# Expert-weight split rescheduled across tiles: new chunk table rows, split order on the scalar engine, and a two-part split on the vector engine

A Trainium2 kernel in raw Bass, reviewed for correctness before it was run.

## The reference

~~~python
import numpy as np
import jax
import jax.numpy as jnp
def _softmax(x, axis=-1):
    return jax.nn.softmax(x, axis=axis)
def _gelu(x):
    return jax.nn.gelu(x, approximate=True)
def _silu(x):
    return jax.nn.silu(x)
def _sigmoid(x):
    return jax.nn.sigmoid(x)
def _layernorm(x, axis=-1, eps=1e-05):
    m = jnp.mean(x, axis=axis, keepdims=True)
    v = jnp.var(x, axis=axis, keepdims=True)
    return (x - m) / jnp.sqrt(v + eps)
def _scatter_add(tgt, idx, src, axis=0):
    return tgt.at[idx].add(src)
def _segment_sum(src, seg, n):
    return jax.ops.segment_sum(src, seg, n)
kernel_name = 'mk_xattn_ffn_d1_seqx_r4_0881f4'
def setup_inputs(seed: int=0):
    np.random.seed(seed)
    _w = jnp.asarray
    def _rec_inputs():
        import jax
        import jax.numpy as jnp
        _rk = jax.random.key(seed)
        x = 0.5 + 0.2887 * jax.random.normal(jax.random.fold_in(_rk, 1), (4, 512, 512), jnp.float32)
        _lenS = 512 - jax.random.randint(jax.random.fold_in(_rk, 7), (4,), 0, max(1, 512 // 4) + 1, jnp.int32)
        _lenS2 = 512 - jax.random.randint(jax.random.fold_in(_rk, 8), (4,), 0, max(1, 512 // 4) + 1, jnp.int32)
        _ctx_512P = jax.random.normal(jax.random.fold_in(_rk, 11), (4, 16, 128), jnp.float32)
        _ctx_512c = jax.random.dirichlet(jax.random.fold_in(_rk, 511), 0.3 * jnp.ones((16,), jnp.float32), (4, 512))
        _ctx_512t = jnp.einsum('bsk,bkd->bsd', _ctx_512c, _ctx_512P)
        _ctx_512t = _ctx_512t * jax.lax.rsqrt(jnp.mean(jnp.square(_ctx_512t)) + 1e-12) * 0.953939
        ctx_512 = -0.000392918 + 0.999932 * (_ctx_512t + 0.3 * jax.random.normal(jax.random.fold_in(_rk, 611), (4, 512, 128), jnp.float32))
        return (x, ctx_512)
    x, ctx_512 = _rec_inputs()
    def _L0_xattn_setup():
        import jax, jax.numpy as jnp
        import numpy as np
        B, N, D = (16, 512, 128)
        H = 4
        TOP_K_RATIO = 0.3
        key = jax.random.key(seed)
        k1, k2, k3, k4 = jax.random.split(key, 4)
        h = jax.random.normal(k1, (B, N, D), dtype=jnp.float32)
        adj_raw = jax.random.uniform(k2, (B, N, N), dtype=jnp.float32)
        lim = 1.0 / np.sqrt(D)
        Wq = jax.random.uniform(k3, (D, D), minval=-lim, maxval=lim, dtype=jnp.float32)
        Wk = jax.random.uniform(k4, (D, D), minval=-lim, maxval=lim, dtype=jnp.float32)
        gamma_raw = jnp.float32(-0.85)
        return {'h': h, 'adj_raw': adj_raw, 'Wq': Wq, 'Wk': Wk, 'gamma_raw': gamma_raw}
    _L0_xattn_all = _L0_xattn_setup()
    _L0_xattn_in = {k: v for k, v in _L0_xattn_all.items() if k in ('Wq', 'Wk', 'gamma_raw')}
    del _L0_xattn_all
    def _L0_ffn_setup():
        import jax, jax.numpy as jnp
        import numpy as np
        ALPHA = 1.702
        LIMIT = 7.0
        TOP_K = 4
        B, S, H = (1, 256, 512)
        E, D = (16, 512)
        key = jax.random.key(seed)
        ks = jax.random.split(key, 7)
        s = 0.02
        return {'hidden_states': jax.random.normal(ks[0], (B, S, H), dtype=jnp.float32), 'router_weight': jax.random.normal(ks[1], (E, H), dtype=jnp.float32) * s, 'router_bias': jax.random.normal(ks[2], (E,), dtype=jnp.float32) * s, 'gate_up_proj': jax.random.normal(ks[3], (E, H, 2 * D), dtype=jnp.float32) * s, 'gate_up_proj_bias': jax.random.normal(ks[4], (E, 2 * D), dtype=jnp.float32) * s, 'down_proj': jax.random.normal(ks[5], (E, D, H), dtype=jnp.float32) * s, 'down_proj_bias': jax.random.normal(ks[6], (E, H), dtype=jnp.float32) * s}
    _L0_ffn_all = _L0_ffn_setup()
    _L0_ffn_in = {k: v for k, v in _L0_ffn_all.items() if k in ('router_weight', 'router_bias', 'gate_up_proj', 'gate_up_proj_bias', 'down_proj', 'down_proj_bias')}
    del _L0_ffn_all
    return {'x': x, 'ctx_512': ctx_512, 'L0_xattn_Wq': _L0_xattn_in['Wq'], 'L0_xattn_Wk': _L0_xattn_in['Wk'], 'L0_xattn_gamma_raw': _L0_xattn_in['gamma_raw'], 'L0_ffn_router_weight': _L0_ffn_in['router_weight'], 'L0_ffn_router_bias': _L0_ffn_in['router_bias'], 'L0_ffn_gate_up_proj': _L0_ffn_in['gate_up_proj'], 'L0_ffn_gate_up_proj_bias': _L0_ffn_in['gate_up_proj_bias'], 'L0_ffn_down_proj': _L0_ffn_in['down_proj'], 'L0_ffn_down_proj_bias': _L0_ffn_in['down_proj_bias']}
def reference(x, ctx_512, L0_xattn_Wq, L0_xattn_Wk, L0_xattn_gamma_raw, L0_ffn_router_weight, L0_ffn_router_bias, L0_ffn_gate_up_proj, L0_ffn_gate_up_proj_bias, L0_ffn_down_proj, L0_ffn_down_proj_bias):
    import jax
    import jax.numpy as jnp
    def _L0_xattn_ref(h, adj_raw, Wq, Wk, gamma_raw):
        import jax, jax.numpy as jnp
        import numpy as np
        B, N, D = (16, 512, 128)
        H = 4
        TOP_K_RATIO = 0.3
        b, n, dm = h.shape
        d = dm // H
        Q = (h @ Wq.T).reshape(b, n, H, d).transpose(0, 2, 1, 3)
        K = (h @ Wk.T).reshape(b, n, H, d).transpose(0, 2, 1, 3)
        sim = jnp.einsum('bhnd,bhmd->bnm', Q, K) / (jnp.sqrt(jnp.float32(d)) * H)
        k = max(1, int(n * TOP_K_RATIO))
        topk_vals = jax.lax.top_k(sim, k)[0]
        threshold = topk_vals[:, :, -1:]
        sparse_mask = (sim >= threshold).astype(sim.dtype)
        A_learned = jax.nn.sigmoid(sim) * sparse_mask
        A_learned = (A_learned + jnp.swapaxes(A_learned, -1, -2)) * 0.5
        gamma = jax.nn.sigmoid(gamma_raw)
        return (1.0 - gamma) * adj_raw + gamma * A_learned
    def _L0_ffn_ref(hidden_states, router_weight, router_bias, gate_up_proj, gate_up_proj_bias, down_proj, down_proj_bias):
        import jax, jax.numpy as jnp
        import numpy as np
        ALPHA = 1.702
        LIMIT = 7.0
        TOP_K = 4
        B, S, H = (1, 256, 512)
        E, D = (16, 512)
        batch, seq, hdim = hidden_states.shape
        x = hidden_states.reshape(-1, hdim)
        T = x.shape[0]
        logits = x @ router_weight.T + router_bias
        top_val, top_idx = jax.lax.top_k(logits, TOP_K)
        top_val = jax.nn.softmax(top_val, axis=-1)
        router_scores = jnp.zeros_like(logits).at[jnp.arange(T)[:, None], top_idx].set(top_val)
        gate_up = jnp.einsum('th,ehd->etd', x, gate_up_proj) + gate_up_proj_bias[:, None, :]
        gate = gate_up[..., ::2]
        up = gate_up[..., 1::2]
        gate = jnp.minimum(gate, LIMIT)
        up = jnp.clip(up, -LIMIT, LIMIT)
        glu = gate * jax.nn.sigmoid(gate * ALPHA)
        out = jnp.einsum('etd,edh->eth', (up + 1.0) * glu, down_proj) + down_proj_bias[:, None, :]
        out = out * router_scores.T[:, :, None]
        out = out.sum(axis=0)
        return out.reshape(batch, seq, hdim)
    x = x + _L0_xattn_ref(ctx_512, _layernorm(x, axis=-1), L0_xattn_Wq, L0_xattn_Wk, L0_xattn_gamma_raw)
    x = x + _L0_ffn_ref(_layernorm(x, axis=-1), L0_ffn_router_weight, L0_ffn_router_bias, L0_ffn_gate_up_proj, L0_ffn_gate_up_proj_bias, L0_ffn_down_proj, L0_ffn_down_proj_bias)
    return x
_drawn_inputs = setup_inputs
def setup_inputs(seed=0):
    import zlib
    import numpy as np
    out = dict(_drawn_inputs(seed))
    spreads = {}
    factors = {'L0_ffn_router_bias': 6.067,
     'L0_ffn_gate_up_proj_bias': 8.0,
     'L0_ffn_down_proj_bias': 6.205}
    for name, (base, spread) in spreads.items():
        noise = np.random.default_rng([zlib.crc32(name.encode()), seed]).standard_normal(out[name].shape)
        drawn = base * np.exp(spread * noise) if base else spread * noise
        out[name] = jnp.asarray(drawn.astype(out[name].dtype))
    for name, factor in factors.items():
        out[name] = (out[name] * factor).astype(out[name].dtype)
    return out
~~~

## The kernel before

This version passed the check below.

Parts that the change does not touch are left out, as marked.

~~~python
import concourse.bass as bass
from concourse import mybir
from contextlib import ExitStack
P = 128
NB, N, H = 4, 512, 512
C = 128
HEADS = 4
E, TOP_K, D = 16, 4, 512
RT = N // P
NT = NB * RT
TOKENS = NB * N
HC = H // P
KEEP = max(1, int(N * 0.3))
SIM_SCALE = 1.0 / ((C // HEADS) ** 0.5 * HEADS)
ALPHA, LIMIT = 1.702, 7.0
EPS = 1e-5
NEG = -3.0e38
GAINS = (0.8, 0.7, 0.6, 0.5, 0.4, 0.3)
QUANTILE, DENSITY = 0.54, 0.345
AIM = KEEP - 4.5
BIG = 2.0 ** 100
UNROLL = 4
TILES = -(-(TOKENS * TOP_K // P + E - 1) // UNROLL) * UNROLL
SLOTS = E * TOKENS
GU = 2 * D
WIDE = GU + H
TABLE = TILES + 4
LAPS = TILES // UNROLL
AT_ONCE = 2
def xattn_moe_kernel(nc, x, ctx_in, wq, wk, gamma_raw, rw, rb, gup, gupb, dwn, dwnb, out):
    f32r = mybir.dt.float32r
    fp32, u32, i32 = mybir.dt.float32, mybir.dt.uint32, mybir.dt.int32
    ALU = mybir.AluOpType
    ACT = mybir.ActivationFunctionType
    AX = mybir.AxisListType
# ... lines 36 to 40 left out
    xn_d = nc.dram_tensor("xn_rows", [TOKENS + P, H], fp32, kind="Internal").ap()
    acc_d = nc.dram_tensor("acc_rows", [TOKENS + P, H], fp32, kind="Internal").ap()
    slot_d = nc.dram_tensor("slot_rows", [SLOTS + P, 2], u32, kind="Internal").ap()
    ctx = ExitStack()
    with ctx:
        def sb(name, shape, dt=fp32):
            return ctx.enter_context(nc.sbuf_tensor(name, shape, dt))
        def sem(name):
            return ctx.enter_context(nc.semaphore(name))
        banks = [ctx.enter_context(nc.psum_tensor(f"bank{i}", [P, 512], fp32)) for i in range(2)]
        bank67 = [ctx.enter_context(nc.psum_tensor(f"bank{i}", [P, 512], fp32)) for i in range(2, 4)]
        psG = [ctx.enter_context(nc.psum_tensor(f"gate_up_ps{i}", [P, GU], fp32)) for i in range(2)]
        ps_q, ps_k = banks
        ps_s = bank67
        ps_t = [psG[0][:, 0:512], psG[0][:, 512:1024]]
        ps_bd = psG[1][:, 0:512]
        ps_m = psG[1][:, 512:1024]
        ps_logit = ps_m[:, 0:RT * E]
        ps_rank = ps_m[:, 64:64 + RT * E]
        ps_rw = ps_m[:, 128:128 + HC * E]
        ps_ok = ps_m[:, 256:256 + RT]
        ps_scT = ps_t[0][0:E, :]
        ps_x, ps_h = banks
        ps_y = bank67
        raw_w = sb("raw_w", [P, HC, WIDE])
        raw_b = sb("raw_b", [P, HC, GU // HC])
        bgu = sb("bgu", [P, 2, GU])
        gslot = sb("gslot", [P, UNROLL, 2], u32)
        aslot = sb("aslot", [P, UNROLL, 2], u32)
        ident = sb("ident", [P, P])
        tile_tab = sb("tile_tab", [1, 9, TABLE], i32)
        laps_tab = sb("laps_tab", [1, 1], i32)
        slot_i = sb("slot_i", [P, NT * TOP_K], u32)
        payload = sb("payload", [P, NT * TOP_K, 2], u32)
        at = -(-nc.sbuf_base // 64) * 64
        half_bytes = 2 * HC * WIDE * 4
        w = nc.alloc_sbuf_tensor_at("w", [P, 2, 2, HC, WIDE], f32r, offset=at)
        even_half = sb("even_half", [P, half_bytes // 4 + 16])
        free = [at + 2 * half_bytes]
        def tile_sb(name, shape, dt=fp32):
            n = 4
            for d in shape[1:]:
                n *= d
            t = nc.alloc_sbuf_tensor_at(name, shape, dt, offset=free[0])
            free[0] += -(-n // 64) * 64
            return t
        xg = tile_sb("xg", [P, UNROLL, H])
        xh, xl = tile_sb("xh", [P, 2, H], f32r), tile_sb("xl", [P, 2, H], f32r)
        gu = tile_sb("gu", [P, GU])
        gc, uc = tile_sb("gc", [P, D]), tile_sb("uc", [P, D])
        sg, h1 = tile_sb("sg", [P, D]), tile_sb("h1", [P, D])
        hb = tile_sb("hb", [P, 2, D])
        hh, hl = tile_sb("hh", [P, 2, D], f32r), tile_sb("hl", [P, 2, D], f32r)
        yb = tile_sb("yb", [P, 2, H])
        x_sb = sb("x_sb", [P, NT, H])
# ... lines 96 to 98 left out
        rw_sb = sb("rw_sb", [E, H])
        rwT = sb("rwT", [P, HC * E])
        rb_sb = sb("rb_sb", [P, E])
        bd_sb = sb("bd_sb", [E, H])
# ... lines 103 to 105 left out
        slot0_e = sb("slot0_e", [P, E])
        token_id = sb("token_id", [P, NT], i32)
        gam = sb("gam", [P, 4])
        eps_c = sb("eps_c", [P, 1])
# ... lines 110 to 120 left out
        okf = sb("okf", [P, 1])
        oki = sb("oki", [P, 1], i32)
        guess = sb("guess", [P, RT])
        nguess = sb("nguess", [P, 2, RT])
# ... lines 125 to 131 left out
        A = sb("A", [P, RT, N])
        pads = (SLOTS + P) // P
        pad_i = A[:, 0, 0:pads].bitcast(i32)
        pad_rows = A[:].rearrange("p r n -> p (r n)")[:, N:N + 2 * pads].bitcast(i32).rearrange("p (a t) -> p a t", t=2)
        zero_rows = A[:, 3, :]
        x1 = sb("x1", [P, RT, N])
# ... lines 138 to 148 left out
        ek = sb("ek", [P, RT, TOP_K])
        dl = sb("dl", [P, RT, TOP_K])
        ex = sb("ex", [P, RT, TOP_K])
        den = sb("den", [P, RT])
        score = sb("score", [P, RT, TOP_K])
        hot = sb("hot", [P, RT, TOP_K, E])
        hotv = sb("hotv", [P, RT, TOP_K, E])
        onehot = sb("onehot", [P, RT, E])
        before = sb("before", [P, NT + 1, E])
        dense = sb("dense", [P, RT, E])
        denseT = sb("denseT", [E, RT * P])
        pos = sb("pos", [P, RT, E])
        posk = sb("posk", [P, RT, TOP_K])
        base_out = x1
        cnt = sb("cnt", [1, E])
        jtab = sb("jtab", [1, E])
        til = sb("til", [1, E])
        cum = sb("cum", [1, 2, E])
        ttab = sb("ttab", [1, TABLE])
        alt = sb("alt", [1, E])
        flat_a, flat_x = A[0:1].rearrange("p r n -> p (r n)"), xn2T[0:1].rearrange("p r n -> p (r n)")
        cmp_t = flat_a[:, 0:TABLE * E].rearrange("p (t e) -> p t e", e=E)
        tf = flat_a[:, TABLE * E:TABLE * (E + 8)].rearrange("p (w t) -> p w t", w=8)
        cmp_w = flat_x[:, 0:TABLE * E].rearrange("p (t e) -> p t e", e=E)
        ncmp = flat_x[:, TABLE * E:TABLE * E + E * E].rearrange("p (t e) -> p t e", e=E)
        lapj = sb("lapj", [1, LAPS])
        S = {}
        for name in ("const_in", "ctx_in_s", "bias_in", "pad_out", "pool_c", "dve_c", "wT_ps", "wT_done", "gam_done",
                     "ctxT_ps", "ctxT_done", "q_ps", "k_ps", "qk_done", "s_ps", "s_done", "sig_done",
                     "a_done", "at_ps", "x1_done", "var1", "sd1", "aff1", "base_done", "var2", "sd2", "aff2",
                     "xn2_done", "xn2_out", "xt_ps", "xt_done", "logit_ps", "dl_done", "ex_done", "hot_done",
                     "rank_ps", "dense_done", "scT_ps", "scT_done", "bd_ps", "bo_done", "acc_out", "slots_done",
                     "payload_done", "scat", "chain", "cnt_ps", "table_done", "guess_done", "counted", "moved", "ok_done", "ok_ps",
                     "raw_in", "hi_done", "lo_done", "xT_ps", "xh_done", "xl_done", "gu_ps", "gu_read", "gc_done", "sg_done",
                     "h_done", "hT_ps", "hh_done", "hl_done", "y_ps", "y_done", "added",
                     "fin", "all_added", "achain", "pchain", "turn"):
            S[name] = sem(name)
        x_in = [sem(f"x_in{b}") for b in range(NB)]
        gslot_in = [sem(f"gslot_in{k}") for k in range(UNROLL)]
        aslot_in = [sem(f"aslot_in{k}") for k in range(UNROLL)]
        gathered = [sem(f"gathered{k}") for k in range(UNROLL)]
        def known(T, below=1):
            return isinstance(T, int) and T < below
        def entry(eng, row, T, lo, hi):
            cell = tile_tab[0:1, row, T:T + 1] if isinstance(T, int) else tile_tab[0:1, row, bass.ds(T, 1)]
            return eng.value_load(cell, min_val=lo, max_val=hi)
        def final_lap(eng):
            return eng.value_load(laps_tab[0:1, 0:1], min_val=TOKENS * TOP_K // P // UNROLL - 1, max_val=LAPS - 1)
        def slot_count(T, k):
# ... lines 198 to 200 left out
        def _(sp):
# ... lines 202 to 214 left out
            def load_expert(e):
                gate_up, down, bias = (gup_v[e], dwn_v[e], gupb[e:e + 1, :]) if isinstance(e, int) else (
                    gup_v[bass.ds(e, 1)].rearrange("a p c d -> p (a c) d"),
                    dwn_v[bass.ds(e, 1)].rearrange("a p c d -> p (a c) d"), gupb[bass.ds(e, 1), :])
                sp.dma_start(raw_w[:, :, 0:GU], gate_up).then_inc(S["raw_in"], 16)
                sp.dma_start(raw_w[:, :, GU:WIDE], down).then_inc(S["raw_in"], 16)
                sp.dma_start(raw_b[:].rearrange("p c d -> p (c d)"), bias.broadcast_to([P, GU])).then_inc(S["raw_in"], 16)
            load_expert(0)
            for b in range(NB):
# ... lines 224 to 227 left out
                sp.dma_start(acc_d[rows, :].rearrange("(r p) h -> p r h", p=P), base_out[:]).then_inc(S["acc_out"], 16)
            with sp.Fori(1, E) as e:
                sp.wait_ge(S["lo_done"], HC * e)
                load_expert(e)
            sp.wait_ge(S["all_added"], 1)
# ... lines 233 to 235 left out
        def _(pool):
# ... lines 237 to 250 left out
            pool.iota(jtab[:], pattern=[[P, E]], base=0, channel_multiplier=0, **kw).then_inc(c, 1)
            pool.iota(ttab[:], pattern=[[1, TABLE]], base=0, channel_multiplier=0, **kw).then_inc(c, 1)
            pool.memset(alt[:], -1.0).then_inc(c, 1)
            pool.iota(lapj[:], pattern=[[UNROLL, LAPS]], base=0, channel_multiplier=0, **kw).then_inc(c, 1)
# ... lines 255 to 263 left out
            def scatter(batches, count):
                for k in range(scattered[0], min(scattered[0] + count, batches * RT * TOP_K)):
                    if k == 0:
                        pool.wait_ge(S["pad_out"], 48)
                    if k % (RT * TOP_K) == 0:
                        pool.wait_ge(S["payload_done"], k // (RT * TOP_K) + 1)
                    pool.indirect_dma_start(slot_d, bass.IndirectOffsetOnAxis(slot_i[:, k:k + 1], 0),
                                            payload[:, k, :], None).then_inc(S["scat"], 16)
                    scattered[0] += 1
            for b in range(NB):
                for it, gain in enumerate(GAINS):
                    for h in range(2):
                        rr = slice(2 * h, 2 * h + 2)
                        pool.wait_ge(S["counted"], RT * (len(GAINS) * b + it) + 2 * h + 2)
                        link(pool.tensor_scalar(step_u[:, h, 0:2], signs[:, b % 2, rr], float(N - 2 * AIM),
                                                -gain / 2, ALU.add, ALU.mult))
                        link(pool.tensor_tensor(step_u[:, h, 2:4], step_u[:, h, 0:2], slope[:, b % 2, rr], ALU.mult))
# ... lines 281 to 284 left out
                pool.wait_ge(S["raw_in"], 48)
                pool.tensor_copy(w[:, 0, 0, b, :], raw_w[:, b, :]).then_inc(S["hi_done"], 1)
                pool.tensor_copy(bgu[:, 0, b * (GU // HC):(b + 1) * (GU // HC)], raw_b[:, b, :])
                pool.wait_ge(S["hi_done"], b + 1)
                pool.tensor_tensor(w[:, 0, 1, b, :], raw_w[:, b, :], w[:, 0, 0, b, :].bitcast(fp32),
                                   ALU.subtract).then_inc(S["lo_done"], 1)
            scatter(NB, NT * TOP_K)
            pool.wait_ge(S["scat"], 16 * NT * TOP_K)
# ... lines 293 to 295 left out
            def gather(T, k):
# ... lines 297 to 299 left out
                pool.sem_inc(S["turn"], 1)
                pool.indirect_dma_start(xg[:, k, :], None, xn_d,
                                        bass.IndirectOffsetOnAxis(gslot[:, k, 0:1], 0)).then_inc(gathered[k], 16)
            def add(T, k):
                pool.wait_ge(S["y_done"], T + 1)
                if not known(T):
                    pool.wait_ge(S["added"], 16 * T)
                pool.sem_inc(S["turn"], 1)
                pool.indirect_dma_start(acc_d, bass.IndirectOffsetOnAxis(aslot[:, k, 0:1], 0),
                                        yb[:, k % 2, :], None, compute_op=ALU.add).then_inc(S["added"], 16)
            def step(T, k):
                gather(T + 2, (k + 2) % UNROLL)
# ... lines 312 to 317 left out
            for T in range(UNROLL):
                step(T, T)
            with pool.Fori(1, final + 1) as lap:
                for k in range(UNROLL):
                    step(UNROLL * lap + k, k)
# ... lines 323 to 331 left out
        def _(act):
# ... lines 333 to 417 left out
            act.wait_ge(S["cnt_ps"], 1)
            def load_slots(T, k, buf, done, off=None):
                off = entry(act, 0, T, 0, SLOTS) if off is None else off
                act.dma_start(buf[:, k, :], slot_d[bass.ds(off, P), :]).then_inc(done[k], 16)
            def high_x(T, k):
                act.wait_ge(S["xT_ps"], T + 1)
# ... lines 424 to 434 left out
                    act.wait_ge(S["h_done"], T)
                nc.scalar.activation(sg[:], gc[:], ACT.Sigmoid, scale=ALPHA).then_inc(S["sg_done"], 1)
            def scale_y(T, k):
                act.wait_ge(aslot_in[k], slot_count(T, k))
                act.wait_ge(S["y_ps"], T + 2)
                if not known(T, 2):
                    act.wait_ge(S["added"], 16 * (T - 1))
                nc.scalar.mul(yb[:, k % 2, :], ps_y[k % 2][:],
                              aslot[:, k, 1:2].bitcast(fp32)).then_inc(S["y_done"], 1)
            def split_high(T, k):
                some, first, end = entry(act, 5, T, 0, 1), entry(act, 3, T, 0, HC - 1), entry(act, 4, T, 0, HC)
                buf, got, freed = entry(act, 6, T, 0, 1), entry(act, 7, T, 1, 48 * E), entry(act, 8, T, 1, TABLE)
                with act.If(some):
                    with act.Fori(first, end) as c:
                        act.wait_ge(S["raw_in"], got)
                        act.wait_ge(S["y_ps"], freed)
                        nc.scalar.copy(w[:, bass.ds(buf, 1), 0, bass.ds(c, 1), :].rearrange("p a c d -> p (a c d)"),
                                       raw_w[:, bass.ds(c, 1), :].rearrange("p c d -> p (c d)")).then_inc(S["hi_done"], 1)
            def step(T, k):
                load_slots(T + 3, (k + 3) % UNROLL, gslot, gslot_in)
                off = entry(act, 0, T + 1, 0, SLOTS)
                if not known(T):
                    high_h(T - 1, (k - 1) % UNROLL)
                high_x(T + 1, (k + 1) % UNROLL)
                sigmoid(T, k)
                split_high(T, k)
                if not known(T):
                    scale_y(T - 1, (k - 1) % UNROLL)
                if not known(T, 3):
                    act.wait_ge(S["added"], 16 * (T - 2))
                load_slots(T + 1, (k + 1) % UNROLL, aslot, aslot_in, off)
            final = final_lap(act)
            for T in range(3):
                load_slots(T, T, gslot, gslot_in)
            load_slots(0, 0, aslot, aslot_in)
            high_x(0, 0)
            for T in range(UNROLL):
                step(T, T)
            with act.Fori(1, final + 1) as lap:
                for k in range(UNROLL):
                    step(UNROLL * lap + k, k)
            high_h(UNROLL * final + (UNROLL - 1), UNROLL - 1)
            scale_y(UNROLL * final + (UNROLL - 1), UNROLL - 1)
        @block.tensor
        def _(pe):
            T_ = nc.tensor.transpose
            pe.wait_ge(S["pool_c"], 5)
            pe.wait_ge(S["const_in"], 96)
            T_(ps_k[:, 0:P], wq_sb[:], ident[:])
            T_(ps_k[:, P:2 * P], wk_sb[:], ident[:])
            for c in range(HC):
                last = T_(ps_rw[:, c * E:(c + 1) * E], rw_sb[:, c * P:(c + 1) * P], ident[0:E, 0:E])
            last.then_inc(S["wT_ps"], 1)
# ... lines 488 to 507 left out
            for b in range(NB):
# ... lines 509 to 523 left out
                for r in range(RT):
                    i = RT * b + r
                    pe.wait_ge(S["xn2_done"], i + 1)
                    if i >= 2:
                        pe.wait_ge(S["xt_done"], i - 1)
                    for c in range(HC):
                        last = T_(ps_t[r % 2][:, c * P:(c + 1) * P], xn2[:, r, c * P:(c + 1) * P], ident[:])
                    last.then_inc(S["xt_ps"], 1)
# ... lines 532 to 534 left out
                for r in range(RT):
                    for c in range(HC):
                        last = nc.tensor.matmul(ps_logit[:, r * E:(r + 1) * E], xn2T[:, r, c * P:(c + 1) * P],
                                                rwT[:, c * E:(c + 1) * E], start=(c == 0), stop=(c == HC - 1))
                last.then_inc(S["logit_ps"], 1)
                pe.wait_ge(S["hot_done"], b + 1)
# ... lines 541 to 560 left out
            def tr_x(T, k):
                pe.wait_ge(gathered[k], slot_count(T, k))
                if not known(T):
                    pe.wait_ge(S["xl_done"], T)
                for c in range(HC):
                    last = T_(ps_x[:, c * P:(c + 1) * P], xg[:, k, c * P:(c + 1) * P], ident[:])
                last.then_inc(S["xT_ps"], 1)
            def tr_h(T, k):
                pe.wait_ge(S["h_done"], T + 1)
                if not known(T):
                    pe.wait_ge(S["hl_done"], T)
                for c in range(HC):
                    last = T_(ps_h[:, c * P:(c + 1) * P], hb[:, k % 2, c * P:(c + 1) * P], ident[:])
                last.then_inc(S["hT_ps"], 1)
            def product(out_ps, high, low, buf, cols):
                n_mm = 3 * HC
                m = 0
                for c in range(HC):
                    rows = slice(c * P, (c + 1) * P)
                    for lhs, part in ((high, 0), (high, 1), (low, 0)):
                        last = nc.tensor.matmul(out_ps, lhs[:, rows],
                                                w[:, bass.ds(buf, 1), part, c, cols].rearrange("p a d -> p (a d)"),
                                                start=(m == 0), stop=(m == n_mm - 1))
                        m += 1
                return last
            def gate_up(T, k, half, buf):
                cols = slice(half * 512, (half + 1) * 512)
                last = product(psG[k % 2][:, cols], xh[:, k % 2, :], xl[:, k % 2, :], buf, cols)
                if half:
                    last.then_inc(S["gu_ps"], 1)
            def down(T, k, buf):
                pe.wait_ge(S["hl_done"], T + 1)
                if not known(T, 2):
                    pe.wait_ge(S["y_done"], T - 1)
                product(ps_y[k % 2][:], hh[:, k % 2, :], hl[:, k % 2, :], buf, slice(GU, WIDE)).then_inc(S["y_ps"], 1)
            def step(T, k):
                buf, need = entry(pe, 1, T, 0, 1), entry(pe, 2, T, HC, HC * E)
                pe.wait_ge(S["lo_done"], need)
                pe.wait_ge(S["xl_done"], T + 1)
                if not known(T, 2):
                    pe.wait_ge(S["gu_read"], T - 1)
                gate_up(T, k, 0, buf)
                if not known(T):
                    tr_h(T - 1, (k - 1) % UNROLL)
                tr_x(T + 1, (k + 1) % UNROLL)
                gate_up(T, k, 1, buf)
                if not known(T):
                    down(T - 1, (k - 1) % UNROLL, entry(pe, 1, T - 1, 0, 1))
            final = final_lap(pe)
            tr_x(0, 0)
            for T in range(UNROLL):
                step(T, T)
            with pe.Fori(1, final + 1) as lap:
                for k in range(UNROLL):
                    step(UNROLL * lap + k, k)
            last_tile = UNROLL * final + (UNROLL - 1)
            buf = entry(pe, 1, last_tile, 0, 1)
            tr_h(last_tile, UNROLL - 1)
            down(last_tile, UNROLL - 1, buf)
        @block.vector
        def _(dve):
            n = [0]
            V = nc.vector
# ... lines 624 to 648 left out
            def prepare(b):
# ... lines 650 to 663 left out
                dve.wait_ge(S["sd1"], b + 1)
                send(V.tensor_scalar(slope[:, b % 2, :], sd1[:, 0, :], 1.0 / (N * DENSITY), None, ALU.mult))
                V.scalar_tensor_tensor(out=nguess[:, b % 2, :], in0=sd1[:, 0, :], scalar=-QUANTILE, in1=mv1[:, 0, :, 0],
                                       op0=ALU.mult, op1=ALU.subtract).then_inc(S["guess_done"], 1)
                link(V.reciprocal(rs[:], sd1[:, 1, :]))
                link(V.tensor_scalar(rs[:], rs[:], gam[:, 3:4], None, ALU.mult))
                link(V.tensor_tensor(b1[:], mv1[:, 1, :, 0], rs[:], ALU.mult))
                link(V.tensor_scalar(b1[:], b1[:], -1.0, None, ALU.mult))
                V.tensor_scalar(s1[:], rs[:], 1.0, None, ALU.add).then_inc(S["aff1"], 1)
            def thresholds(b):
                dve.wait_ge(S["moved"], 2 * len(GAINS) * (b + 1))
                link(V.tensor_scalar(guess[:], nguess[:, b % 2, :], -1.0, None, ALU.mult))
                for r in range(RT):
                    link(V.scalar_tensor_tensor(out=marks[:], in0=sim[:, b % 2, r, :], scalar=guess[:, r:r + 1],
                                                in1=minus_big[:].broadcast_to([P, N]), op0=ALU.is_ge, op1=ALU.mult,
                                                accum_out=above[:, r:r + 1]))
                    link(V.tensor_tensor(work[:], marks[:], sim[:, b % 2, r, :], ALU.add))
                    link(V.max(top8[:, r, :], work[:]))
                link(V.tensor_scalar(above[:], above[:], 1.0 / BIG, float(KEEP - 1), ALU.mult, ALU.add))
                link(V.tensor_tensor(pick[:], iota8[:].unsqueeze(1).broadcast_to([P, RT, 8]),
                                     above[:].unsqueeze(2).broadcast_to([P, RT, 8]), ALU.is_equal))
# ... lines 685 to 689 left out
                link(V.tensor_reduce(okf[:], ps_ok, AX.X, ALU.add))
                link(V.tensor_scalar(oki[:], okf[:], float(P * RT), None, ALU.is_lt))
                failed = dve.value_load(oki[0:1, 0:1], min_val=0, max_val=1)
                with dve.If(failed):
                    for r in range(RT):
                        V.tensor_copy(work[:], sim[:, b % 2, r, :])
                        dve.drain()
                        with dve.Fori(0, (KEEP - 1) // 8):
                            V.max(top8[:, r, :], work[:])
                            dve.drain()
                            V.match_replace(work[:], top8[:, r, :], work[:], NEG)
                            dve.drain()
                        V.max(top8[:, r, :], work[:])
                        dve.drain()
                        V.tensor_copy(thr[:, r:r + 1], top8[:, r, (KEEP - 1) % 8:(KEEP - 1) % 8 + 1])
                        dve.drain()
            prepare(0)
            for b in range(NB):
# ... lines 708 to 739 left out
                link(V.tensor_tensor(b2[:], mv[:, :, 0], r2[:], ALU.mult))
                V.tensor_scalar(b2[:], b2[:], -1.0, None, ALU.mult).then_inc(S["aff2"], 1)
                dve.wait_ge(S["logit_ps"], b + 1)
                link(V.tensor_tensor(logit[:], ps_logit.rearrange("p (r e) -> p r e", e=E),
                                     rb_sb[:].unsqueeze(1).broadcast_to([P, RT, E]), ALU.add))
                for r in range(RT):
                    link(V.max(best[:, r, :], logit[:, r, :]))
                    link(V.max_index(best_i[:, r, :], best[:, r, :], logit[:, r, :]))
                V.tensor_tensor(dl[:], best[:, :, 0:TOP_K], best[:, :, 0:1].broadcast_to([P, RT, TOP_K]),
                                ALU.subtract).then_inc(S["dl_done"], 1)
                link(V.tensor_copy(ek[:], best_i[:, :, 0:TOP_K]))
                link(V.tensor_tensor(hot[:].rearrange("p r k e -> p (r k) e"),
# ... lines 752 to 788 left out
            link(V.tensor_reduce(til[:], ncmp, AX.X, ALU.add))
            link(V.tensor_scalar(til[:], til[:], 1.0, None, ALU.max))
            link(V.tensor_copy(cum[:, 0, :], til[:]))
            src = 0
            for s in (1, 2, 4, 8):
                link(V.tensor_tensor(cum[:, 1 - src, s:E], cum[:, src, s:E], cum[:, src, 0:E - s], ALU.add))
                link(V.tensor_copy(cum[:, 1 - src, 0:s], cum[:, src, 0:s]))
                src = 1 - src
            link(V.tensor_scalar(lapj[:], lapj[:], cum[:, src, E - 1:E], None, ALU.is_lt))
            link(V.tensor_reduce(tf[:, 0, 0:1], lapj[:], AX.X, ALU.add))
            link(V.tensor_scalar(laps_tab[:], tf[:, 0, 0:1], -1.0, None, ALU.add))
            link(V.tensor_tensor(cmp_t, ttab[:].unsqueeze(2).broadcast_to([1, TABLE, E]),
                                 cum[:, src, :].unsqueeze(1).broadcast_to([1, TABLE, E]), ALU.is_ge))
            link(V.tensor_reduce(tf[:, 0, :], cmp_t, AX.X, ALU.add))
            link(V.tensor_tensor(cmp_w, cmp_t, til[:].unsqueeze(1).broadcast_to([1, TABLE, E]), ALU.mult))
            link(V.tensor_reduce(tf[:, 1, :], cmp_w, AX.X, ALU.add))
            link(V.tensor_tensor(cmp_w, cmp_t, alt[:].unsqueeze(1).broadcast_to([1, TABLE, E]), ALU.mult))
            link(V.tensor_reduce(tf[:, 2, :], cmp_w, AX.X, ALU.add))
            link(V.tensor_tensor(tf[:, 3, :], ttab[:], tf[:, 1, :], ALU.subtract))
            link(V.tensor_scalar(tf[:, 3, :], tf[:, 3, :], float(P), None, ALU.mult))
            link(V.scalar_tensor_tensor(out=tf[:, 3, :], in0=tf[:, 0, :], scalar=float(TOKENS), in1=tf[:, 3, :],
                                        op0=ALU.mult, op1=ALU.add))
            link(V.tensor_scalar(tf[:, 3, :], tf[:, 3, :], float(SLOTS), None, ALU.min))
            tabs = lambda row: tf[:, row, 0:TABLE - 1]
            link(V.tensor_tensor(tabs(4), tf[:, 0, 1:TABLE], tabs(0), ALU.subtract))
            link(V.tensor_scalar(tabs(4), tabs(4), float(HC), None, ALU.mult))
            link(V.tensor_tensor(tabs(5), ttab[:, 0:TABLE - 1], tabs(1), ALU.subtract))
            link(V.tensor_scalar(tabs(5), tabs(5), float(AT_ONCE), None, ALU.mult))
            link(V.tensor_scalar(tabs(6), tabs(5), float(AT_ONCE), float(HC), ALU.add, ALU.min))
            link(V.tensor_tensor(tabs(6), tabs(6), tabs(4), ALU.max))
            link(V.tensor_scalar(tabs(5), tabs(5), float(HC), None, ALU.min))
            link(V.tensor_tensor(tabs(7), tabs(6), tabs(5), ALU.is_gt))
            link(V.tensor_scalar(tabs(4), tabs(0), float(E - 1), None, ALU.is_lt))
            link(V.tensor_tensor(tabs(7), tabs(7), tabs(4), ALU.mult))
            link(V.tensor_scalar(tabs(5), tabs(5), float(HC - 1), None, ALU.min))
            ints = lambda row: tile_tab[:, row, 0:TABLE - 1]
            link(V.tensor_copy(ints(0), tabs(3)))
            link(V.tensor_scalar(ints(8), tabs(1), 1.0, None, ALU.add))
            link(V.tensor_copy(ints(1), tabs(2)))
            link(V.tensor_scalar(tabs(0), tabs(0), float(E - 1), None, ALU.min))
            link(V.tensor_scalar(ints(2), tabs(0), 1.0, float(HC), ALU.add, ALU.mult))
            link(V.tensor_copy(ints(3), tabs(5)))
            link(V.tensor_copy(ints(4), tabs(6)))
            link(V.tensor_copy(ints(5), tabs(7)))
            link(V.tensor_scalar(ints(6), tabs(2), -1.0, 1.0, ALU.mult, ALU.add))
            link(V.tensor_scalar(tabs(0), tabs(0), 2.0, 48.0, ALU.add, ALU.mult))
            V.tensor_scalar(ints(7), tabs(0), float(48 * E), None, ALU.min).then_inc(S["table_done"], 1)
            dve.wait_ge(S["table_done"], 1)
            dve.wait_ge(S["slots_done"], 1)
            dve.wait_ge(S["acc_out"], 16 * NB)
            dve.wait_ge(S["xn2_out"], 16 * NB)
            c0 = n[0]
            def low_x(T, k):
                dve.wait_ge(S["xh_done"], T + 1)
                V.tensor_tensor(xl[:, k % 2, :], ps_x[:], xh[:, k % 2, :].bitcast(fp32),
                                ALU.subtract).then_inc(S["xl_done"], 1)
            def low_h(T, k):
                dve.wait_ge(S["hh_done"], T + 1)
                V.tensor_tensor(hl[:, k % 2, :], ps_h[:], hh[:, k % 2, :].bitcast(fp32),
                                ALU.subtract).then_inc(S["hl_done"], 1)
            def gate(T, k, buf):
                dve.wait_ge(S["gu_ps"], T + 1)
                V.tensor_tensor(gu[:], psG[k % 2][:], bgu[:, bass.ds(buf, 1), :].rearrange("p a d -> p (a d)"),
                                ALU.add).then_inc(S["gu_read"], 1)
                dve.wait_ge(S["gu_read"], T + 1)
                gv = gu[:].rearrange("p (d t) -> p t d", t=2)
                V.tensor_scalar(gc[:], gv[:, 0, :], LIMIT, None, ALU.min).then_inc(S["gc_done"], 1)
                V.tensor_scalar(uc[:], gv[:, 1, :], LIMIT, -LIMIT, ALU.min, ALU.max).then_inc(S["chain"], 1)
                dve.wait_ge(S["chain"], 2 * T + (c0 + 1))
                dve.wait_ge(S["gc_done"], T + 1)
                V.scalar_tensor_tensor(out=h1[:], in0=uc[:], scalar=1.0, in1=gc[:], op0=ALU.add,
                                       op1=ALU.mult).then_inc(S["chain"], 1)
                dve.wait_ge(S["chain"], 2 * T + (c0 + 2))
                dve.wait_ge(S["sg_done"], T + 1)
                if not known(T, 2):
                    dve.wait_ge(S["hT_ps"], T - 1)
                V.tensor_tensor(hb[:, k % 2, :], h1[:], sg[:], ALU.mult).then_inc(S["h_done"], 1)
            def split_low(T, k):
                some, first, end = entry(dve, 5, T, 0, 1), entry(dve, 3, T, 0, HC - 1), entry(dve, 4, T, 0, HC)
                nbuf, need = entry(dve, 6, T, 0, 1), entry(dve, 2, T, HC, HC * E)
                with dve.If(some):
                    with dve.Fori(first, end) as c:
                        dve.wait_ge(S["hi_done"], need + c + 1)
                        bcols = bgu[:].rearrange("p a (c d) -> p a c d", c=HC)
                        V.tensor_copy(bcols[:, bass.ds(nbuf, 1), bass.ds(c, 1), :].rearrange("p a c d -> p (a c d)"),
                                      raw_b[:, bass.ds(c, 1), :].rearrange("p c d -> p (c d)"))
                        V.tensor_tensor(w[:, bass.ds(nbuf, 1), 1, bass.ds(c, 1), :].rearrange("p a c d -> p (a c d)"),
                                        raw_w[:, bass.ds(c, 1), :].rearrange("p c d -> p (c d)"),
                                        w[:, bass.ds(nbuf, 1), 0, bass.ds(c, 1), :].rearrange("p a c d -> p (a c d)").bitcast(fp32),
                                        ALU.subtract).then_inc(S["lo_done"], 1)
            def step(T, k):
                buf = entry(dve, 1, T, 0, 1)
                if not known(T):
                    low_h(T - 1, (k - 1) % UNROLL)
                low_x(T + 1, (k + 1) % UNROLL)
                gate(T, k, buf)
                split_low(T, k)
            final = final_lap(dve)
            low_x(0, 0)
            for T in range(UNROLL):
                step(T, T)
            with dve.Fori(1, final + 1) as lap:
                for k in range(UNROLL):
                    step(UNROLL * lap + k, k)
            low_h(UNROLL * final + (UNROLL - 1), UNROLL - 1)
_INS = ["x", "ctx_512", "L0_xattn_Wq", "L0_xattn_Wk", "L0_xattn_gamma_raw", "L0_ffn_router_weight",
        "L0_ffn_router_bias", "L0_ffn_gate_up_proj", "L0_ffn_gate_up_proj_bias", "L0_ffn_down_proj",
        "L0_ffn_down_proj_bias"]
_OUTS = [((4, 512, 512), "float32")]
def kernel(**inputs):
    import numpy as _np
    import concourse.bacc as _bacc
    from concourse import mybir as _mybir
    from concourse.bass_utils import run_bass_kernel_spmd as _run
    nc = _bacc.Bacc("TRN2", target_bir_lowering=False, num_devices=1)
    arrays, args = {}, []
    for name in _INS:
        a = _np.ascontiguousarray(_np.atleast_1d(_np.asarray(inputs[name])))
        arrays[f"in_{name}_dram"] = a
        args.append(nc.dram_tensor(f"in_{name}_dram", a.shape, _mybir.dt.from_np(a.dtype), kind="ExternalInput").ap())
    for i, (shape, dtype) in enumerate(_OUTS):
        dt = _mybir.dt.from_np(_np.dtype(dtype))
        args.append(nc.dram_tensor(f"out_{i}_dram", shape, dt, kind="ExternalOutput").ap())
# ... lines 912 to 915 left out
~~~

## The change

While tiles of one expert are multiplied, the next expert's weights are split chunk by chunk into high and low parts in the other half of `w`. The change starts that split one tile later, when the other half is already free. It runs the scalar engine's high copies before the sigmoid. The vector engine does the first low chunk before the gate and the rest after it. A new table row says whether chunks remain after the first.

~~~diff
--- before.py
+++ after.py
@@ -67,9 +67,9 @@
         bgu = sb("bgu", [P, 2, GU])
         gslot = sb("gslot", [P, UNROLL, 2], u32)
         aslot = sb("aslot", [P, UNROLL, 2], u32)
         ident = sb("ident", [P, P])
-        tile_tab = sb("tile_tab", [1, 9, TABLE], i32)
+        tile_tab = sb("tile_tab", [1, 10, TABLE], i32)
         laps_tab = sb("laps_tab", [1, 1], i32)
         slot_i = sb("slot_i", [P, NT * TOP_K], u32)
         payload = sb("payload", [P, NT * TOP_K, 2], u32)
         at = -(-nc.sbuf_base // 64) * 64
@@ -169,8 +169,9 @@
         flat_a, flat_x = A[0:1].rearrange("p r n -> p (r n)"), xn2T[0:1].rearrange("p r n -> p (r n)")
         cmp_t = flat_a[:, 0:TABLE * E].rearrange("p (t e) -> p t e", e=E)
         tf = flat_a[:, TABLE * E:TABLE * (E + 8)].rearrange("p (w t) -> p w t", w=8)
         cmp_w = flat_x[:, 0:TABLE * E].rearrange("p (t e) -> p t e", e=E)
+        more_f = flat_x[:, TABLE * E + E * E:TABLE * (E + 1) + E * E]
         ncmp = flat_x[:, TABLE * E:TABLE * E + E * E].rearrange("p (t e) -> p t e", e=E)
         lapj = sb("lapj", [1, LAPS])
         S = {}
         for name in ("const_in", "ctx_in_s", "bias_in", "pad_out", "pool_c", "dve_c", "wT_ps", "wT_done", "gam_done",
@@ -455,10 +456,10 @@
                 off = entry(act, 0, T + 1, 0, SLOTS)
                 if not known(T):
                     high_h(T - 1, (k - 1) % UNROLL)
                 high_x(T + 1, (k + 1) % UNROLL)
+                split_high(T, k)
                 sigmoid(T, k)
-                split_high(T, k)
                 if not known(T):
                     scale_y(T - 1, (k - 1) % UNROLL)
                 if not known(T, 3):
                     act.wait_ge(S["added"], 16 * (T - 2))
@@ -813,14 +814,18 @@
             link(V.tensor_tensor(tabs(4), tf[:, 0, 1:TABLE], tabs(0), ALU.subtract))
             link(V.tensor_scalar(tabs(4), tabs(4), float(HC), None, ALU.mult))
             link(V.tensor_tensor(tabs(5), ttab[:, 0:TABLE - 1], tabs(1), ALU.subtract))
             link(V.tensor_scalar(tabs(5), tabs(5), float(AT_ONCE), None, ALU.mult))
-            link(V.tensor_scalar(tabs(6), tabs(5), float(AT_ONCE), float(HC), ALU.add, ALU.min))
+            link(V.tensor_scalar(tabs(6), tabs(5), float(HC), None, ALU.min))
+            link(V.tensor_scalar(tabs(5), tabs(5), -float(AT_ONCE), 0.0, ALU.add, ALU.max))
             link(V.tensor_tensor(tabs(6), tabs(6), tabs(4), ALU.max))
             link(V.tensor_scalar(tabs(5), tabs(5), float(HC), None, ALU.min))
             link(V.tensor_tensor(tabs(7), tabs(6), tabs(5), ALU.is_gt))
             link(V.tensor_scalar(tabs(4), tabs(0), float(E - 1), None, ALU.is_lt))
             link(V.tensor_tensor(tabs(7), tabs(7), tabs(4), ALU.mult))
+            link(V.scalar_tensor_tensor(out=more_f[:, 0:TABLE - 1], in0=tabs(5), scalar=1.0, in1=tabs(6),
+                                        op0=ALU.add, op1=ALU.is_lt))
+            link(V.tensor_tensor(tile_tab[:, 9, 0:TABLE - 1], more_f[:, 0:TABLE - 1], tabs(4), ALU.mult))
             link(V.tensor_scalar(tabs(5), tabs(5), float(HC - 1), None, ALU.min))
             ints = lambda row: tile_tab[:, row, 0:TABLE - 1]
             link(V.tensor_copy(ints(0), tabs(3)))
             link(V.tensor_scalar(ints(8), tabs(1), 1.0, None, ALU.add))
@@ -862,28 +867,30 @@
                 dve.wait_ge(S["sg_done"], T + 1)
                 if not known(T, 2):
                     dve.wait_ge(S["hT_ps"], T - 1)
                 V.tensor_tensor(hb[:, k % 2, :], h1[:], sg[:], ALU.mult).then_inc(S["h_done"], 1)
-            def split_low(T, k):
-                some, first, end = entry(dve, 5, T, 0, 1), entry(dve, 3, T, 0, HC - 1), entry(dve, 4, T, 0, HC)
-                nbuf, need = entry(dve, 6, T, 0, 1), entry(dve, 2, T, HC, HC * E)
-                with dve.If(some):
-                    with dve.Fori(first, end) as c:
-                        dve.wait_ge(S["hi_done"], need + c + 1)
-                        bcols = bgu[:].rearrange("p a (c d) -> p a c d", c=HC)
-                        V.tensor_copy(bcols[:, bass.ds(nbuf, 1), bass.ds(c, 1), :].rearrange("p a c d -> p (a c d)"),
-                                      raw_b[:, bass.ds(c, 1), :].rearrange("p c d -> p (c d)"))
-                        V.tensor_tensor(w[:, bass.ds(nbuf, 1), 1, bass.ds(c, 1), :].rearrange("p a c d -> p (a c d)"),
-                                        raw_w[:, bass.ds(c, 1), :].rearrange("p c d -> p (c d)"),
-                                        w[:, bass.ds(nbuf, 1), 0, bass.ds(c, 1), :].rearrange("p a c d -> p (a c d)").bitcast(fp32),
-                                        ALU.subtract).then_inc(S["lo_done"], 1)
+            def split_chunk(c, nbuf, need):
+                dve.wait_ge(S["hi_done"], need + c + 1)
+                bcols = bgu[:].rearrange("p a (c d) -> p a c d", c=HC)
+                V.tensor_copy(bcols[:, bass.ds(nbuf, 1), bass.ds(c, 1), :].rearrange("p a c d -> p (a c d)"),
+                              raw_b[:, bass.ds(c, 1), :].rearrange("p c d -> p (c d)"))
+                V.tensor_tensor(w[:, bass.ds(nbuf, 1), 1, bass.ds(c, 1), :].rearrange("p a c d -> p (a c d)"),
+                                raw_w[:, bass.ds(c, 1), :].rearrange("p c d -> p (c d)"),
+                                w[:, bass.ds(nbuf, 1), 0, bass.ds(c, 1), :].rearrange("p a c d -> p (a c d)").bitcast(fp32),
+                                ALU.subtract).then_inc(S["lo_done"], 1)
             def step(T, k):
-                buf = entry(dve, 1, T, 0, 1)
+                buf, nbuf, need = entry(dve, 1, T, 0, 1), entry(dve, 6, T, 0, 1), entry(dve, 2, T, HC, HC * E)
+                some, more = entry(dve, 5, T, 0, 1), entry(dve, 9, T, 0, 1)
+                first, end = entry(dve, 3, T, 0, HC - 1), entry(dve, 4, T, 0, HC)
                 if not known(T):
                     low_h(T - 1, (k - 1) % UNROLL)
                 low_x(T + 1, (k + 1) % UNROLL)
+                with dve.If(some):
+                    split_chunk(first, nbuf, need)
                 gate(T, k, buf)
-                split_low(T, k)
+                with dve.If(more):
+                    with dve.Fori(first + 1, end) as c:
+                        split_chunk(c, nbuf, need)
             final = final_lap(dve)
             low_x(0, 0)
             for T in range(UNROLL):
                 step(T, T)
~~~

## The check

The check is the build for the chip, then a run in the instruction-level simulator with its race detector on. The run must end, and the outputs must be finite and agree with the reference within bounds. The ways it can end:

A. it passes
B. a data race: two accesses to the same memory (SBUF, PSUM or DRAM) that nothing orders, a PSUM bank conflict among them
C. a semaphore race: a wait that different increments can meet, or an increment or clear that is not ordered with a wait and can change what the wait sees
D. deadlock or hang: instructions wait on each other for ever, whether the build finds the cycle, the simulator stops, or the run times out
E. NaN or inf turns up in an output or on the way
F. wrong values: finite, but they differ from the reference by more than the check allows
G. a read of memory that was never written or still holds another tile's data, or an access out of bounds
H. the build refuses the kernel: no space, an operand or instruction that the hardware rules do not allow, or a check of the builder such as low-precision accumulation
I. the chip stops the program with an error

## The review, before the run

**Chunk table.** Let j be a tile's index within its expert.
- `tabs(6)` takes min(2j, 4) before `tabs(5)` becomes max(2j−2, 0). A last tile raises the end to 4.
- A one-tile expert gets 0..4. Two tiles get none, then 0..4. Three get none, 0..2, 2..4. Four or more get none, 0..2, 2..4, then none.
- Each expert is therefore covered exactly once, whatever its tile count.
- `more_f` is (first + 1 < end), taken before first is clipped to `HC - 1`, and multiplied by the `E - 1` test in `tabs(4)`. It agrees with `some`, because every non-empty range holds at least two chunks.
- Ends stay within 0..4 because `til` is at least 1, so e[T+1] − e[T] is at most 1. The `entry` bounds hold.

**Scratch.** TABLE is 84.
- `more_f` occupies 1600..1684 of `flat_x`, directly after `ncmp` (1344..1600) and inside 2048 words.
- `tf` ends at 2016 of `A`, so a ninth row would not have fitted there.
- PE's reads of `xn2T` end before `logit_ps`, which DVE has waited for.
- Row 9 exists in `[1, 10, TABLE]`. Its write is linked, and `c0 = n[0]` is read afterwards, so the `chain` counts in `gate` stay right.

**Counts.** ACT increments `hi_done` for each c in first..end. DVE waits for `need + c + 1` with c = first, then first+1..end, and increments `lo_done` once per chunk. With Pool's four for expert 0, both reach 4(e+1). These are the values PE's `need` and SP's `HC * e` expect.

**Deadlock, the main suspicion.** DVE now waits for `hi_done` before `gate(T)`.
- If ACT still ran `sigmoid(T)` first, it would wait for `gc_done` from that gate and close a cycle. The swap of `split_high` and `sigmoid` removes it.
- In a one-tile expert, `split_high(T)` needs `y_ps >= T + 1`. `scale_y` waits T+2 for tile T, so the count carries a base of one and this means `down(T-1)`.
- `down(T-1)` needs `low_h(T-1)`, which DVE runs before the new wait, and `high_h(T-1)`, which ACT runs before the split.
- PE's preceding `gate_up(T)` needs `gu_read >= T - 1`, and `tr_h(T-1)` needs `h_done >= T`. Both belong to earlier DVE steps.
- `raw_in` depends on `lo_done` reaching 4(e+1), finished in DVE's previous expert. There is no cycle.

**Reuse of `w` and `bgu`.**
- The high copy waits for `freed`, after the old expert's last `down`. The low write follows through `hi_done`.
- The early `bgu` write goes to `nbuf`, while `gate(T)` reads `buf`. The last old read of `nbuf` was closed by the `gu_read` wait of an earlier gate.
- `raw_w` and `raw_b` are reloaded only after all four `lo_done` increments.

**Overlay at the first tile.** `w[:, 1]` lies over attention buffers, and ACT no longer passes `sigmoid(0)` before writing it. `high_x(1)` still comes first. It needs `tr_x(1)`, which waits `xl_done >= 1`. That comes from `low_x(0)`, after DVE's `acc_out`, `xn2_out`, `slots_done` and `table_done` waits. The order is kept.

**Numerics.** The same copies and subtractions produce the same operands. Row 9 holds exact zeros and ones converted to i32, a conversion the other table rows already use.

**Least trust.** `dve.Fori(first + 1, end)` has a start whose static maximum is 4. If the builder bounds c by the start rather than the end, `bass.ds(c, 1)` could be refused; at run time c never exceeds 3. Seven table values now live across a step, and `tile_tab` grows by 336 bytes per partition. Both look affordable, but the left-out allocations hide the exact margin.

A 0.77, B 0.04, C 0.02, D 0.05, E 0.01, F 0.03, G 0.02, H 0.05, I 0.01

Forecast: A

## The result

The version passed the check.

## Which parts matter

Each of these was run through the same check:

- the change without its part at lines 71 to 71 (from `tile_tab = sb("tile_tab", [1, 9, TABLE], i32)`) of the kernel before: was refused by the build ("IndexError: index 9 for dimension 1 is out of range [0, 9) for [1, 9, 84]. Note bass does not support negative indexing. /   line 919, in kernel: xattn_moe_kernel(nc, *args) /   line 621, in xattn_moe_kernel: @block.vector")
- the change without its part at lines 866 to 885 (from `def split_low(T, k):`) of the kernel before: passed the check

## Why

**Every expert is split exactly once.** With j the tile's index inside its expert, `tabs(5)` first holds 2j. The end is taken from that value, min(2j, 4), before `-float(AT_ONCE), 0.0, ALU.add, ALU.max` turns it into the start, max(2j−2, 0). `tabs(4)` raises the last tile's end to 4.
- One tile gets 0..4.
- Two tiles get nothing, then 0..4.
- Three tiles get nothing, 0..2, 2..4.
- From the fourth tile on, start and end are both 4, so nothing is left.

Had the two new lines been exchanged, both would hold max(2j−2, 0) up to 4. A three-tile expert would then lose chunks 0 and 1, and PE's `pe.wait_ge(S["lo_done"], need)` would never be met. This was not run.

**Row 9.** The row is `more_f`, that is start + 1 < end, times `tabs(4)`, which by then holds e < E−1. Without that factor, DVE could enter the second part for the last expert, where ACT, gated by row 5, copies nothing (not run). All ranges above hold two or four chunks, so row 9 equals row 5 on every tile. `more_f` uses words 1600 to 1684 of `flat_x`, after `ncmp`. The row needs the larger `tile_tab`: without that part the build refused the kernel with "index 9 for dimension 1 is out of range [0, 9)".

**No cycle between ACT and DVE.** In a DVE step the order is `low_h(T - 1)`, `low_x(T + 1)`, the first `split_chunk`, then `gate(T)`. In an ACT step it is `high_h(T - 1)`, `high_x(T + 1)`, `split_high(T)`, then `sigmoid(T)`. DVE waits at `split_chunk` for `hi_done`, which ACT gives in `split_high(T)`. ACT waits for DVE's gate only later, in `sigmoid(T)`.

In the old ACT order, `sigmoid(T)` stands before `split_high(T)`. ACT would hold at `sigmoid(T)`, needing `gc` from DVE's `gate(T)`. DVE would hold at `split_chunk`, which stands before that gate, needing ACT's later copy. That pairing was not run, and the head of `sigmoid` is left out above.

**The tightest case is a one-tile expert.** There `freed` asks for `y_ps` of T + 1. `scale_y` waits T + 2 for tile T, so T + 1 means `down(T - 1)`. In PE's step T that call follows `gate_up(T)`, which needs `lo_done`, `xl_done` of T + 1 and `gu_read` of T − 1. It also follows `tr_h(T - 1)`, which needs `h_done` of T and `hl_done` of T − 1, and `tr_x(T + 1)`, which needs `gathered`. All but `gathered` come from earlier DVE steps, or from Pool for expert 0's `lo_done`; Pool's waits around the gather are partly left out above. The call itself needs:
- `hl_done` from `low_h(T - 1)`, before the split in DVE's step;
- `y_done` of T − 2, that is `scale_y(T - 3)`, from ACT's step T − 2.

None of the waits printed above stands behind the new ones. With two or more tiles the copy starts at j = 1, and the needed `down` already belongs to PE's previous step.

**Buffers.** The early bias copy writes half `nbuf` of `bgu`, while `gate(T)` reads half `buf`. The last read of the other half was closed by `dve.wait_ge(S["gu_read"], T + 1)` in an earlier gate. `raw_w` is reloaded only after `sp.wait_ge(S["lo_done"], HC * e)`, so not between the two parts of a split. `split_chunk` does not increment `chain`, so the counts 2T + c0 + 1 and 2T + c0 + 2 in `gate` stay exact.

**What the runs decide.** With the whole DVE part left out, the version passed. The new ranges and the new ACT order therefore pass the check with the old DVE order too, where row 9 is written but not read. The full version adds the early chunk and passed. Not settled: whether the inputs contained a one-tile expert, in particular a one-tile expert 0, where `split_high(0)` would now precede `sigmoid(0)` over the overlaid half of `w`. A version that reads row 5 in place of row 9 was not run, and whether the schedule is faster is also open.

## On a chip

The bias `tensor_copy` in `split_chunk` carries no increment of its own; a later gate reads its bytes by way of the next instruction's `lo_done` and PE's `gu_ps`. The page "VectorE: DVE Perf Modes" of the Trainium skill says the drain between two vector instructions is not a visibility fence, though the stale reads it reports came from consecutive instructions and here much work lies between. No chip run is shown.

## The review in hindsight

The forecast was right. The deciding step was "DVE now waits for `hi_done` before `gate(T)`", followed by the two step orders and the one-tile case, where "this means `down(T-1)`". Listing the chunk ranges for one to four tiles closed the counts.

The list of what `down(T-1)` needs has gaps. It leaves out the `lo_done` and `xl_done` waits ahead of `gate_up(T)`, which earlier DVE steps or Pool meet, and `gathered` in `tr_x(T + 1)`, which Pool gives. The gap that matters most is `pe.wait_ge(S["y_done"], T - 1)`. For tile T − 1 that is `y_done` of T − 2, given by ACT, the engine under suspicion. It is harmless because `scale_y(T - 3)` stands in ACT's step T − 2, but it should have been followed.

The review saw that row 9 "agrees with `some`" and stopped short of saying that the row is then redundant. The place named for least trust, `dve.Fori(first + 1, end)`, built and ran.

## What to carry to other kernels

When a wait is moved ahead of work that another engine needs, write both engines' step orders side by side and check that the awaited increment comes before that engine's own wait for the moved work. Do it for the tightest case, here an expert of one tile, and follow every wait of each call on the path. When a table of ranges is shifted, list the ranges for each short length and check that they cover everything once; a new table row also needs its place in the declared shape, as the refused build showed.
